# A change to a kernel

A Trainium2 kernel in Tile for eight cores. Each change is traced through the code before it is run; then its result is given, and at the end why.

## The inputs

From the reference program:

~~~python
kernel_name = 'mk_early_fusion_d1_tok_img768_r4_2cabc1'
~~~

The reference program's inputs, by name, type and shape, before any split over the cores:

~~~text
x: bfloat16 [8, 3, 96, 96]
txt: bfloat16 [8, 512, 192]
L0_tok_W: bfloat16 [192, 768]
L0_tok_b: bfloat16 [192]
L0_attn_Wq: bfloat16 [192, 192]
L0_attn_Wk: bfloat16 [192, 192]
L0_attn_Wv: bfloat16 [192, 192]
L0_attn_Wo: bfloat16 [192, 192]
L0_attn_gammas: bfloat16 [3]
L0_attn_gn_weight: bfloat16 [192]
L0_attn_gn_bias: bfloat16 [192]
L0_ffn_router_w: bfloat16 [16, 192]
L0_ffn_w1: bfloat16 [192, 3072]
L0_ffn_w2: bfloat16 [3072, 192]
~~~

## The kernel

This version passes the check below.

~~~python
import numpy as np
import ml_dtypes
from concourse import bass, mybir
from concourse.libnrt import get_dma_mask_from_physical, logical_to_physical_core_id, PhysicalAddress
BF = mybir.dt.bfloat16
F32 = mybir.dt.float32
AF = mybir.ActivationFunctionType
OP = mybir.AluOpType
AX = mybir.AxisListType
L = 548
NB = 5
D = 192
NW = 24
NP = 36
EPS = 1e-5
CA = 384
PS = bass.MemoryType.PSUM
def input_shard_spec():
    ax = ("core_a", "core_b", "hbm")
    return {"x": (ax, None, None, None), "txt": (ax, None, None)}
def _expert(w):
    return w if w < 8 else 8 + (w - 8) // 2
def kernel(tc, ins, outs):
    nc = tc.nc
    V, S, G, T, SP = nc.vector, nc.scalar, nc.gpsimd, nc.tensor, nc.sync
    out = outs[0]
    x = ins["x"]
    with (
        tc.tile_pool(name="const", bufs=1) as cp,
        tc.tile_pool(name="sb", bufs=3) as sb,
        tc.tile_pool(name="sbT", bufs=8) as sbT,
        tc.tile_pool(name="psS", bufs=3, space=PS) as psS,
        tc.tile_pool(name="psT", bufs=2, space=PS) as psT,
        tc.tile_pool(name="psO", bufs=1, space=PS) as psO,
        tc.tile_pool(name="psY", bufs=1, space=PS) as psY,
        tc.tile_pool(name="psX", bufs=1, space=PS) as psX,
    ):
        def bank(pool, dt=F32):
            return pool.tile([128, 512 if dt == F32 else 1024], dt, name="bank")
        ntmp = [0]
        def tmp(dt=F32):
            ntmp[0] += 1
            return bank((psO, psY)[ntmp[0] % 2], dt)
        def order(inst, prev):
            tc.add_manual_dep(inst.ins, prev.ins.name,
                              mybir.DependencyInfo(mybir.DependencyClass.NoSync, mybir.DependencyReason.DATA),
                              reason="order")
        pe_prev = [None]
        def pch(inst):
            if pe_prev[0] is not None:
                order(inst, pe_prev[0])
            pe_prev[0] = inst
            return inst
        ident = cp.tile([128, 128], BF, name="ident")
        h = cp.tile([128, NB, D], BF, name="h")
        hN = cp.tile([128, 4, D], BF, name="hN")
        wqk = cp.tile([128, 3, D], BF, name="wqk")
        wst = cp.tile([96, 2, 2, D], BF, name="wst")
        wtok = cp.tile([96, 2, 768], BF, name="wtok")
        patch = cp.tile([128, 768], BF, name="patch")
        patchT = cp.tile([128, 6, 128], BF, name="patchT")
        bb = cp.tile([NP, D], BF, name="bb")
        gam = cp.tile([128, 3], BF, name="gam")
        gnp = cp.tile([96, 2, 2], BF, name="gnp")
        rw = cp.tile([16, D], BF, name="rw")
        w1 = cp.tile([128, 2, 3072], BF, name="w1")
        w2 = cp.tile([128, NW, D], BF, name="w2")
        dist = cp.tile([128, L], F32, name="dist")
        dec = cp.tile([128, 3, L], F32, name="dec")
        sel = cp.tile([96, 2, 2, 96], BF, name="sel")
        vmask = cp.tile([128, 4, 128], BF, name="vmask")
        vone = cp.tile([128, 3 * 65], F32, name="vone")
        hd = lambda t: (96 * t + np.arange(96)) // 64
        sel_np = np.zeros((96, 2, 2, 96), np.float32)
        for t in range(2):
            for u in range(2):
                sel_np[:, t, u, :] = hd(t)[:, None] == hd(u)[None, :]
        vm_np = np.zeros((128, 4, 128), np.float32)
        for b in range(4):
            for i in range(5):
                if b < i:
                    vm_np[:, b, 36 + i] = 1.0
        vo_np = np.zeros((128, 3, 65), np.float32)
        vo_np[0:36, :, 64] = 1.0
        sel_d = nc.inline_tensor(sel_np.reshape(96, -1).astype(ml_dtypes.bfloat16), name="sel_c")
        vm_d = nc.inline_tensor(vm_np.reshape(128, -1).astype(ml_dtypes.bfloat16), name="vm_c")
        vo_d = nc.inline_tensor(vo_np.reshape(128, -1), name="vo_c")
        def wload(eng, k, name):
            eng.dma_start(out=wst[:, k, :, :], in_=ins[name][:, :].rearrange("(z p) d -> p z d", p=96))
        def xload(eng, i, c):
            eng.dma_start(out=patch[6 * i:6 * i + 6, 256 * c:256 * c + 256].rearrange("j (r q) -> j r q", r=16),
                          in_=x[0, c, 16 * i:16 * i + 16, :].rearrange("r (j q) -> j r q", q=16))
        S.preload_act_table_set("natural_log_exp_and_others")
        SP.dma_start(out=h[:, 0:4, :], in_=ins["txt"][0, :, :].rearrange("(p s) d -> p s d", s=4))
        SP.dma_start(out=wqk[:, 0, :], in_=ins["L0_attn_Wq"][0:128, :])
        SP.dma_start(out=wqk[:, 1, :], in_=ins["L0_attn_Wk"][0:128, :])
        SP.dma_start(out=wqk[0:64, 2, :], in_=ins["L0_attn_Wq"][128:192, :])
        SP.dma_start(out=wqk[64:128, 2, :], in_=ins["L0_attn_Wk"][128:192, :])
        wload(SP, 0, "L0_attn_Wv")
        S.dma_start(out=wtok[:], in_=ins["L0_tok_W"][:, :].rearrange("(z p) d -> p z d", p=96))
        G.memset(ident[:], 1.0)
        G.affine_select(out=ident[:], in_=ident[:], pattern=[[-1, 128]], compare_op=OP.is_equal,
                        fill=0.0, base=0, channel_multiplier=1)
        G.dma_start(out=gam[:], in_=ins["L0_attn_gammas"][:].partition_broadcast(128))
        G.iota(dist[:], pattern=[[1, L]], base=0, channel_multiplier=-1, allow_small_or_imprecise_dtypes=True)
        V.memset(patch[:], 0.0)
        V.memset(h[:, 4, :], 0.0)
        for n, (i, c) in enumerate([(i, c) for i in range(6) for c in range(3)]):
            xload(G if n % 5 in (1, 3) else SP, i, c)
        SP.dma_start(out=vmask[:].rearrange("p b c -> p (b c)"), in_=vm_d[:, :])
        SP.dma_start(out=bb[:], in_=ins["L0_tok_b"][:].partition_broadcast(NP))
        SP.dma_start(out=vone[:], in_=vo_d[:, :])
        wload(SP, 1, "L0_attn_Wo")
        SP.dma_start(out=hN[:, 0:2, :], in_=ins["txt"][0, 0:256, :].rearrange("(p s) d -> p s d", s=2))
        SP.dma_start(out=hN[:, 2:4, :], in_=ins["txt"][0, 256:512, :].rearrange("(s p) d -> p s d", p=128))
        SP.dma_start(out=rw[:], in_=ins["L0_ffn_router_w"][:, :])
        SP.dma_start(out=gnp[:, 0, :], in_=ins["L0_attn_gn_weight"][:].rearrange("(t p) -> p t", p=96))
        SP.dma_start(out=gnp[:, 1, :], in_=ins["L0_attn_gn_bias"][:].rearrange("(t p) -> p t", p=96))
        SP.dma_start(out=sel[:].rearrange("p a b c -> p (a b c)"), in_=sel_d[:, :])
        SP.dma_start(out=w1[:, 0, :], in_=ins["L0_ffn_w1"][0:128, :])
        SP.dma_start(out=w1[:, 1, :], in_=ins["L0_ffn_w1"][64:192, :])
        SP.dma_start(out=w2[:, 0:8, :], in_=ins["L0_ffn_w2"][0:1024, :].rearrange("(b p) d -> p b d", p=128))
        SP.dma_start(out=w2[:, 8:24, :].rearrange("p (b s) d -> p b s d", s=2),
                     in_=ins["L0_ffn_w2"][1024:3072, :].rearrange("(b p s) d -> p b s d", p=128, s=2))
        wT = cp.tile([96, 2, 576], BF, name="wT")
        woT = cp.tile([96, 2, D], BF, name="woT")
        rwT = cp.tile([128, 2, 16], BF, name="rwT")
        wtokT = cp.tile([128, 6, D], BF, name="wtokT")
        xn = cp.tile([128, NB, D], BF, name="xn")
        xnT = cp.tile([96, 2, 640], BF, name="xnT")
        qp = [cp.tile([128, 640], BF, name=f"qp{k}") for k in range(3)]
        kA = cp.tile([128, L], BF, name="kA")
        kB = cp.tile([128, L], BF, name="kB")
        va = cp.tile([128, NB, 3, 65], BF, name="va")
        wvp = cp.tile([96, 2, 3, 65], BF, name="wvp")
        lng = cp.tile([128, 3], F32, name="lng")
        epsb = cp.tile([128, 1], F32, name="epsb")
        onesm = cp.tile([128, 2], BF, name="onesm")
        oT = cp.tile([97, 2, 640], BF, name="oT")
        V.memset(epsb[:], EPS)
        V.memset(qp[0][64:128, :], 0.0)
        V.memset(qp[1][0:64, :], 0.0)
        V.memset(qp[2][0:64, :], 0.0)
        V.memset(qp[0][0:64, L:640], 0.0)
        V.memset(qp[1][64:128, L:640], 0.0)
        V.memset(qp[2][64:128, L:640], 0.0)
        V.memset(xnT[:, :, L:640], 0.0)
        G.memset(va[:, 0:4, :, 64:65], 1.0)
        G.memset(patchT[:], 0.0)
        G.memset(wvp[:, :, :, 64:65], 0.0)
        G.memset(rwT[0:64, 1, :], 0.0)
        G.memset(onesm[:], 1.0)
        G.memset(onesm[:, 1:2], 0.0)
        G.memset(onesm[0:NP, 1:2], 1.0)
        wd = [L - 128 * i for i in range(NB)]
        sd = [cp.tile([128, 3, wd[i] + 5], F32, name=f"sd{i}") for i in range(NB)]
        pw = [128 * (4 - i) + 128 for i in range(NB)]
        P = [cp.tile([128, 3, pw[i]], BF, name=f"P{i}") for i in range(NB)]
        for i in (3, 2, 1, 0, 4):
            G.memset(sd[i][:, :, wd[i]:wd[i] + 5], -1e30)
            if i:
                G.memset(sd[i][:, :, wd[i] + i:wd[i] + i + 1], 0.0)
            G.memset(P[i][:, :, wd[i] + 5:pw[i]], 0.0)
        st = cp.tile([128, NB, 6], F32, name="st")
        mv = cp.tile([128, NB, 2], F32, name="mv")
        rs = cp.tile([128, NB], F32, name="rs")
        def ln_stats(src, blocks, st, mv, rs):
            for b in blocks:
                V.bn_stats(out=st[:, b, :], in_=src(b))
                V.bn_aggr(out=mv[:, b, :], in_=st[:, b, :])
            b0, b1 = blocks[0], blocks[-1] + 1
            S.activation(out=rs[:, b0:b1], in_=mv[:, b0:b1, 1], func=AF.Ln, bias=epsb[:, 0:1])
            return S.activation(out=rs[:, b0:b1], in_=rs[:, b0:b1], func=AF.Exp, scale=-0.5)
        def ln_apply(eng, src, dst, b, mv, rs):
            return eng.tensor_scalar(out=dst[:, b, :], in0=src(b), scalar1=mv[:, b, 0:1], scalar2=rs[:, b:b + 1],
                              op0=OP.subtract, op1=OP.mult)
        hb = lambda b: h[:, b, :]
        rexp = ln_stats(hb, [0, 1, 2, 3], st, mv, rs)
        for t in range(2):
            pt = bank(psS, BF)
            for k in range(3):
                T.transpose(out=pt[0:96, 128 * k:128 * k + 128], in_=wqk[:, k, 96 * t:96 * t + 96], identity=ident[:])
            S.copy(out=wT[:, t, 0:384], in_=pt[0:96, 0:384])
        pt = tmp(BF)
        for t in range(2):
            for z in range(2):
                T.transpose(out=pt[0:96, 192 * t + 96 * z:192 * t + 96 * z + 96], in_=wst[:, 0, z, 96 * t:96 * t + 96],
                            identity=ident[0:96, 0:96])
        wvev = S.copy(out=wT[:, :, 384:576], in_=pt[0:96, 0:384].rearrange("d (t c) -> d t c", t=2))
        for b in range(4):
            lapply = ln_apply(V, hb, xn, b, mv, rs)
        for t in range(2):
            pt = bank(psT, BF)
            for b in range(4):
                xtr = T.transpose(out=pt[0:96, 128 * b:128 * b + 128], in_=xn[:, b, 96 * t:96 * t + 96], identity=ident[:])
            last_x = (V.tensor_copy if t else S.copy)(out=xnT[:, t, NP:L].rearrange("d (p s) -> d s p", s=4),
                                                      in_=pt[0:96, 0:512].rearrange("d (s p) -> d s p", s=4))
            if t == 0:
                xev = last_x
        for z in range(2):
            pt = tmp(BF)
            for k in range(3):
                for t in range(2):
                    order(T.transpose(out=pt[:, 192 * k + 96 * t:192 * k + 96 * t + 96],
                                      in_=wtok[:, t, 128 * (3 * z + k):128 * (3 * z + k) + 128],
                                      identity=ident[0:96, 0:96]), xtr)
            order(V.tensor_copy(out=wtokT[:, 3 * z:3 * z + 3, :], in_=pt[:, 0:576].rearrange("p (k d) -> p k d", k=3)), last_x)
        order(V.tensor_scalar(out=lng[:], in0=gam[:], scalar1=1e-18, scalar2=None, op0=OP.max), lapply)
        order(S.activation(out=lng[:], in_=lng[:], func=AF.Ln), wvev)
        for hh in range(3):
            order(S.activation(out=dec[:, hh, :], in_=dist[:], func=AF.Exp, scale=lng[:, hh:hh + 1]), xev)
        G.affine_select(out=dec[:, :, 0:128], in_=dec[:, :, 0:128], pattern=[[0, 3], [1, 128]], compare_op=OP.is_ge,
                        fill=0.0, base=0, channel_multiplier=-1)
        def qk(c0, c1):
            n = c1 - c0
            for g in range(3):
                pq = bank(psS) if n > 64 else tmp()
                for t in range(2):
                    T.matmul(out=pq[:, 0:n], lhsT=wT[:, t, 128 * g:128 * g + 128], rhs=xnT[:, t, c0:c1], start=t == 0, stop=t == 1)
                if g == 0:
                    V.tensor_scalar(out=qp[0][0:64, c0:c1], in0=pq[0:64, 0:n], scalar1=0.125, scalar2=None, op0=OP.mult)
                    V.tensor_scalar(out=qp[1][64:128, c0:c1], in0=pq[64:128, 0:n], scalar1=0.125, scalar2=None, op0=OP.mult)
                elif g == 1:
                    S.copy(out=kA[:, c0:c1], in_=pq[:, 0:n])
                else:
                    S.copy(out=kB[:, c0:c1], in_=pq[:, 0:n])
                    S.mul(out=qp[2][64:128, c0:c1], in_=pq[0:64, 0:n], mul=0.125)
        def vblk(b):
            pv = tmp()
            for t in range(2):
                T.matmul(out=pv[:, 0:D], lhsT=xnT[:, t, 128 * b:128 * b + 128], rhs=wT[:, t, 384:576], start=t == 0, stop=t == 1)
            (V.tensor_copy if b % 2 else S.copy)(out=va[:, b, :, 0:64], in_=pv[:, 0:D].rearrange("p (h e) -> p h e", h=3))
        qk(NP, L)
        for b in (3, 2, 1):
            vblk(b)
        for t in range(2):
            G.tensor_copy(out=wvp[:, t, :, 0:64], in_=wT[:, t, 384:576].rearrange("p (h e) -> p h e", h=3))
        G.memset(oT[96:97, 1, :], 1.0)
        px = bank(psX)
        pt = bank(psT, BF)
        for k in range(6):
            T.transpose(out=pt[:, 128 * k:128 * k + 128], in_=patch[:, 128 * k:128 * k + 128], identity=ident[:])
        V.tensor_copy(out=patchT[:, :, 0:NP], in_=pt[:, 0:768].rearrange("p (k c) -> p k c", k=6)[:, :, 0:NP])
        pe = tmp()
        for k in range(6):
            T.matmul(out=pe[:, 0:D], lhsT=patchT[:, k, :], rhs=wtokT[:, k, :], start=k == 0, stop=k == 5)
        V.tensor_tensor(out=h[0:NP, 4, :], in0=pe[0:NP, 0:D], in1=bb[:], op=OP.add)
        ln_stats(hb, [4], st, mv, rs)
        ln_apply(V, hb, xn, 4, mv, rs)
        pt = tmp(BF)
        for t in range(2):
            T.transpose(out=pt[0:96, 128 * t:128 * t + 128], in_=xn[:, 4, 96 * t:96 * t + 96], identity=ident[:])
        S.copy(out=xnT[:, :, 0:NP], in_=pt[0:96, 0:256].rearrange("d (t c) -> d t c", t=2)[:, :, 0:NP])
        vblk(0)
        pv = tmp()
        for b in range(4):
            T.matmul(out=pv[:, 0:195], lhsT=vmask[:, b, :], rhs=va[:, b, :, :].rearrange("p h e -> p (h e)"),
                     start=b == 0, stop=False)
        for t in range(2):
            T.matmul(out=pv[:, 0:195], lhsT=xnT[:, t, 512:640], rhs=wvp[:, t, :, :].rearrange("p h e -> p (h e)"),
                     start=False, stop=t == 1)
        V.tensor_tensor(out=va[:, 4, :, :].rearrange("p h e -> p (h e)"), in0=pv[:, 0:195], in1=vone[:], op=OP.add)
        qk(0, NP)
        pt = tmp(BF)
        for t in range(2):
            for z in range(2):
                T.transpose(out=pt[0:96, 192 * t + 96 * z:192 * t + 96 * z + 96],
                            in_=wst[:, 1, z, 96 * t:96 * t + 96], identity=ident[0:96, 0:96])
        S.copy(out=woT[:], in_=pt[0:96, 0:384].rearrange("d (t c) -> d t c", t=2))
        woP = cp.tile([96, 2, D], BF, name="woP")
        G.tensor_tensor(out=woP[:], in0=woT[:], in1=gnp[:, 0, :].unsqueeze(2).broadcast_to([96, 2, D]), op=OP.mult)
        pt = tmp(BF)
        for t in range(2):
            T.transpose(out=pt[:, 16 * t:16 * t + 16], in_=rw[:, 64 * t:64 * t + 128], identity=ident[0:16, 0:16])
        S.copy(out=rwT[:, 0, :], in_=pt[:, 0:16])
        S.copy(out=rwT[64:128, 1, :], in_=pt[64:128, 16:32])
        units = [(i, hh) for i in (3, 2, 1, 0, 4) for hh in range(3)]
        nms, pTs, pos = {}, {}, {}
        def stage_a(i, hh):
            w = wd[i]
            c0 = 128 * i
            if hh == 0:
                nms[i] = cp.tile([128, 4], F32, name=f"nm{i}")
            nm = nms[i]
            kk = kB if hh == 2 else kA
            parts = [(0, w)] if w <= 512 else [(0, 274), (274, w)]
            init = 0.0 if i else -3.0e38
            for z, (a0, a1) in enumerate(parts):
                sp_ = bank(psS)
                T.matmul(out=sp_[:, 0:a1 - a0], lhsT=qp[hh][:, c0:c0 + 128], rhs=kk[:, c0 + a0:c0 + a1], start=True, stop=True)
                k = hh if z == len(parts) - 1 else 3
                V.tensor_tensor_reduce(out=sd[i][:, hh, a0:a1], in0=sp_[:, 0:a1 - a0], in1=dec[:, hh, a0:a1], scale=1.0,
                                       scalar=init, op0=OP.mult, op1=OP.max, accum_out=nm[:, k:k + 1])
                init = nm[:, 3:4]
            V.tensor_scalar(out=nm[:, hh:hh + 1], in0=nm[:, hh:hh + 1], scalar1=-1.0, scalar2=None, op0=OP.mult)
            S.activation(out=P[i][:, hh, 0:w + 5], in_=sd[i][:, hh, :], func=AF.Exp, bias=nm[:, hh:hh + 1])
        def stage_b(i, hh):
            nj = NB - i
            pt = bank(psT, BF)
            for j in range(nj):
                T.transpose(out=pt[:, 128 * j:128 * j + 128], in_=P[i][:, hh, 128 * j:128 * j + 128], identity=ident[:])
            pT = sbT.tile([128, 640], BF, name="pT")
            (V.tensor_copy if hh == 1 else S.copy)(out=pT[:, 0:128 * nj], in_=pt[:, 0:128 * nj])
            pTs[i, hh] = pT
        def stage_c(i, hh):
            nj = NB - i
            if hh == 0:
                pos[i] = bank(psO)[:, 0:195].rearrange("p (h e) -> p h e", h=3)
            pov, pT = pos[i], pTs[i, hh]
            last = i == units[-1][0]
            ch = pch if last and hh == 2 else (lambda inst: inst)
            for j in range(nj):
                ch(T.matmul(out=pov[:, hh, :], lhsT=pT[:, 128 * j:128 * j + 128], rhs=va[:, i + j, hh, :], start=j == 0, stop=j == nj - 1))
            if hh < 2:
                return
            if last:
                warm(WARM[0])
            c0 = 128 * i
            rc = sb.tile([128, 3], F32, name="rc")
            V.reciprocal(out=rc[:], in_=pov[:, :, 64])
            ob = sb.tile([128, D], BF, name="ob")
            V.tensor_tensor(out=ob[:].rearrange("p (h e) -> p h e", h=3), in0=pov[:, :, 0:64],
                            in1=rc[:].unsqueeze(2).broadcast_to([128, 3, 64]), op=OP.mult)
            oq = sb.tile([128, D], BF, name="oq")
            (V if last else G).tensor_tensor(out=oq[:], in0=ob[:], in1=ob[:], op=OP.mult)
            mc = 1 if i == 4 else 0
            def sums(k, src):
                for t in range(2):
                    ch(T.matmul(out=px[0:96, 2 * t + k:2 * t + k + 1], lhsT=src[:, 96 * t:96 * t + 96], rhs=onesm[:, mc:mc + 1],
                                start=(i, k, t) == (units[0][0], 0, 0), stop=last, skip_group_check=True))
            def flip():
                ot = bank(psY, BF)[0:96, 0:256]
                for t in range(2):
                    ch(T.transpose(out=ot[:, 128 * t:128 * t + 128], in_=ob[:, 96 * t:96 * t + 96], identity=ident[:]))
                S.copy(out=oT[0:96, :, c0:c0 + 128], in_=ot.rearrange("d (t c) -> d t c", t=2))
            if last:
                sums(0, ob)
                sums(1, oq)
                flip()
            else:
                flip()
                sums(0, ob)
                sums(1, oq)
        WARM = (8, 4, 15, 24)
        wb = [None]
        def warm(n):
            if wb[0] is None:
                wb[0] = bank(psS)
            for _ in range(n):
                pch(T.matmul(out=wb[0][:, 0:128], lhsT=ident[:], rhs=ident[:], start=True, stop=True))
        LOOK = 6
        for u in units[:LOOK]:
            stage_a(*u)
        for n, u in enumerate(units):
            if n + LOOK < len(units):
                stage_a(*units[n + LOOK])
            stage_b(*u)
            if n:
                stage_c(*units[n - 1])
        stage_c(*units[-1])
        xn2 = cp.tile([128, NB, D], BF, name="xn2")
        xn2T = cp.tile([128, 2, 512], BF, name="xn2T")
        xn2P = cp.tile([128, 2, 128], BF, name="xn2P")
        h2p = cp.tile([NP, D], F32, name="h2p")
        gsum = cp.tile([96, 2, 2], BF, name="gsum")
        m2 = cp.tile([96, 2], F32, name="m2")
        ga = cp.tile([96, 2], F32, name="ga")
        gv = cp.tile([96, 2], F32, name="gv")
        gc = cp.tile([96, 2], BF, name="gc")
        woS = cp.tile([97, 2, D], BF, name="woS")
        st2 = cp.tile([128, NB, 6], F32, name="st2")
        mv2 = cp.tile([128, NB, 2], F32, name="mv2")
        rs2 = cp.tile([128, NB], F32, name="rs2")
        nmr = cp.tile([128, NB], F32, name="nmr")
        fT = cp.tile([128, 2, 128], BF, name="fT")
        G.memset(xn2[:, 4, :], 0.0)
        G.memset(fT[:], 0.0)
        G.memset(xn2P[:, :, NP:128], 0.0)
        acb = [bank(psT) for _ in range(2)]
        acc = [acb[b % 2][:, 256 * (b // 2):256 * (b // 2) + D] for b in range(4)]
        acc4 = px[:, 64:64 + D]
        for b in range(4):
            T.matmul(out=acc[b], lhsT=ident[:], rhs=hN[:, b, :], start=b < 2, stop=False, skip_group_check=True)
        RN = 1.0 / (64.0 * L)
        V.tensor_scalar(out=gsum[:].rearrange("p t k -> p (t k)"), in0=px[0:96, 0:4], scalar1=RN, scalar2=None, op0=OP.mult)
        pr = bank(psO)[:, 0:D]
        for t in range(2):
            pch(T.matmul(out=pr, lhsT=gnp[:, 1, t:t + 1].broadcast_to([96, 128]), rhs=woT[:, t, :], start=t == 0, stop=False,
                         skip_group_check=True))
        warm(WARM[1])
        pgv = px[0:96, 32:36].rearrange("p (u k) -> p u k", u=2)
        for u in range(2):
            for t in range(2):
                pch(T.matmul(out=pgv[:, u, :], lhsT=sel[:, t, u, :], rhs=gsum[:, t, :], start=t == 0, stop=t == 1))
        pch(T.matmul(out=acc4, lhsT=ident[:], rhs=h[:, 4, :], start=True, stop=False, skip_group_check=True))
        warm(WARM[2])
        S.activation(out=m2[:], in_=pgv[:, :, 0], func=AF.Square)
        for u in range(2):
            V.scalar_tensor_tensor(out=gv[:, u:u + 1], in0=pgv[:, u, 1:2], scalar=m2[:, u:u + 1], in1=m2[:, u:u + 1],
                                   op0=OP.max, op1=OP.subtract)
        S.activation(out=gv[:], in_=gv[:], func=AF.Ln, bias=epsb[0:96, 0:1])
        S.activation(out=gv[:], in_=gv[:], func=AF.Exp, scale=-0.5)
        igc = V.scalar_tensor_tensor(out=gc[:], in0=pgv[:, :, 0], scalar=-1.0, in1=gv[:], op0=OP.mult, op1=OP.mult)
        order(V.tensor_scalar(out=woS[0:96, 0, :], in0=woP[:, 0, :], scalar1=gv[:, 0:1], scalar2=None, op0=OP.mult), igc)
        S.mul(out=woS[0:96, 1, :], in_=woP[:, 1, :], mul=gv[:, 1:2])
        for t in range(2):
            pch(T.matmul(out=pr, lhsT=gc[:, t:t + 1].broadcast_to([96, 128]), rhs=woP[:, t, :], start=False, stop=t == 1,
                         skip_group_check=True))
        S.copy(out=woS[96:97, 1, :], in_=pr[96:97, :])
        for t in range(2):
            for b in range(4):
                ot = oT[0:96 + t, t, NP:L]
                ot = ot[:, 0:256].rearrange("d (p s) -> d s p", s=2)[:, b, :] if b < 2 else ot[:, 128 * b:128 * b + 128]
                pch(T.matmul(out=acc[b], lhsT=ot,
                             rhs=woS[0:96 + t, t, :], start=False, stop=t == 1, skip_group_check=True))
        for t in range(2):
            pch(T.matmul(out=acc4, lhsT=oT[0:96 + t, t, 0:128], rhs=woS[0:96 + t, t, :], start=False, stop=t == 1,
                         skip_group_check=True))
        warm(WARM[3])
        def rstd(b0, b1, n=128):
            S.activation(out=rs2[0:n, b0:b1], in_=mv2[0:n, b0:b1, 1], func=AF.Ln, bias=epsb[0:n, 0:1])
            return S.activation(out=rs2[0:n, b0:b1], in_=rs2[0:n, b0:b1], func=AF.Exp, scale=-0.5)
        rexp = []
        for p in range(2):
            for b in (2 * p, 2 * p + 1):
                order(V.bn_stats(out=st2[:, b, :], in_=acc[b]), igc)
            for b in (2 * p, 2 * p + 1):
                agg = V.bn_aggr(out=mv2[:, b, :], in_=st2[:, b, :])
            rexp.append(rstd(2 * p, 2 * p + 2))
        for p in range(2):
            b = 2 * p + 1
            i = V.scalar_tensor_tensor(out=nmr[:, b:b + 1], in0=mv2[:, b, 0:1], scalar=-1.0, in1=rs2[:, b:b + 1], op0=OP.mult, op1=OP.mult)
            order(i, agg)
            i = V.tensor_scalar(out=xn2[:, b - 1, :], in0=acc[b - 1], scalar1=mv2[:, b - 1, 0:1], scalar2=rs2[:, b - 1:b],
                                op0=OP.subtract, op1=OP.mult)
            if p == 0:
                order(V.bn_stats(out=st2[0:NP, 4, :], in_=acc4[0:NP, :]), i)
                V.bn_aggr(out=mv2[0:NP, 4, :], in_=st2[0:NP, 4, :])
            i = S.activation(out=xn2[:, b, :], in_=acc[b], func=AF.Identity, bias=nmr[:, b:b + 1], scale=rs2[:, b:b + 1])
            order(i, rexp[1])
        ex4 = rstd(4, 5, NP)
        for b in range(4):
            pt = bank(psS, BF)
            for t in range(2):
                pch(T.transpose(out=pt[:, 128 * t:128 * t + 128], in_=xn2[:, b, 64 * t:64 * t + 128], identity=ident[:]))
            xev = (S.copy if b == 2 else V.tensor_copy)(out=xn2T[:, :, 128 * b:128 * b + 128],
                                                       in_=pt[:, 0:256].rearrange("d (t c) -> d t c", t=2))
        cscrB = nc.dram_tensor("cscrB", [16, NP], BF)
        cscrA = nc.dram_tensor("cscrA", [8, 512], BF)
        combA = cp.tile([128, 16, 512], BF, name="combA")
        combB = cp.tile([128, 16, NP], BF, name="combB")
        def router(lhs, nb, early, lg, pc):
            lg = lg.rearrange("p (b e) -> p b e", b=nb)
            for k in range(nb):
                for t in range(2):
                    pch(T.matmul(out=lg[:, k, :], lhsT=lhs(t, k), rhs=rwT[:, t, :], start=t == 0, stop=t == 1,
                                 skip_group_check=True))
            yield
            m8 = cp.tile([128, nb, 8], F32, name=f"m8{nb}")
            th = cp.tile([128, nb, 16], F32, name=f"th{nb}")
            dn = cp.tile([128, nb, 16], F32, name=f"dn{nb}")
            mr = cp.tile([128, nb, 16], F32, name=f"mr{nb}")
            cb = cp.tile([128, 192], BF, name=f"cb{nb}")
            sm = cp.tile([128, nb], F32, name=f"sm{nb}")
            G.memset(cb[:], 0.0)
            for k in range(nb):
                V.max(out=m8[:, k, :], in_=lg[:, k, :])
            V.tensor_tensor(out=th[:], in0=lg, in1=m8[:, :, 0:1].broadcast_to([128, nb, 16]), op=OP.subtract)
            ex = S.activation(out=th[:], in_=th[:], func=AF.Tanh, scale=0.5)
            order(ex, gtab())
            for k in range(nb):
                V.match_replace(out=mr[:, k, :], in_to_replace=m8[:, k, :], in_values=lg[:, k, :], imm_value=-3.0e38)
            V.tensor_tensor(out=mr[:], in0=mr[:], in1=lg, op=OP.is_lt)
            V.tensor_scalar(out=dn[:], in0=th[:], scalar1=-1.0, scalar2=1.0, op0=OP.mult, op1=OP.add)
            V.reciprocal(out=dn[:], in_=dn[:])
            V.scalar_tensor_tensor(out=mr[:], in0=th[:], scalar=1.0, in1=mr[:], op0=OP.add, op1=OP.mult)
            th = dn
            for k in range(nb):
                V.tensor_tensor_reduce(out=mr[:, k, :], in0=mr[:, k, :], in1=th[:, k, :], scale=1.0, scalar=0.0,
                                       op0=OP.mult, op1=OP.add, accum_out=sm[:, k:k + 1])
            V.reciprocal(out=sm[:], in_=sm[:])
            icb = V.tensor_tensor(out=cb[:, 0:16 * nb].rearrange("p (b e) -> p b e", b=nb), in0=mr[:],
                            in1=sm[:].unsqueeze(2).broadcast_to([128, nb, 16]), op=OP.mult)
            yield ex
            if early:
                pc = bank(psO, BF)
                for k in range(nb):
                    pch(T.transpose(out=pc[:, 128 * k:128 * k + 128], in_=cb[:, 16 * k:16 * k + 128], identity=ident[:]))
                n = 128 * nb
            else:
                n = NP
                pch(T.matmul(out=pc, lhsT=cb[:, 0:128], rhs=ident[:, 0:n], start=True, stop=True, skip_group_check=True))
            cT = cp.tile([16, n], BF, name=f"cT{nb}")
            yield cT, V.tensor_copy(out=cT[:], in_=pc[0:16, 0:n])
        gt = []
        def gtab():
            if not gt:
                gt.append(S.preload_act_table_set("gelu_apprx_tanh_and_others"))
                order(gt[0], ex4)
            return gt[0]
        lgb = bank(psO)
        rA = router(lambda t, k: xn2T[:, t, 128 * k:128 * k + 128], 4, True,
                    lgb[:, 0:64], None)
        next(rA)
        lnp = V.tensor_scalar(out=xn2[0:NP, 4, :], in0=acc4[0:NP, :], scalar1=mv2[0:NP, 4, 0:1], scalar2=rs2[0:NP, 4:5],
                              op0=OP.subtract, op1=OP.mult)
        osb = cp.tile([128, NB, D], BF, name="osb")
        hT = [cp.tile([128, 512], BF, name=f"hT{w}") for w in range(NW)]
        hP = [cp.tile([128, 12, NP], BF, name=f"hP{k}") for k in range(2)]
        seq6 = [{'S': psS, 'Y': psY, 'X': psX, 'O': psO}[c] for c in 'SSSYSSOSYSSOSYSSOSYSXSOS']
        nph = [0]
        def w1c(w, t):
            if w < 8:
                return lambda r0, r1: w1[r0:r1, t, 128 * w:128 * w + 128]
            e, s = (w - 8) // 2, (w - 8) % 2
            return lambda r0, r1: w1[r0:r1, t, 1024 + 256 * e:1280 + 256 * e].rearrange("p (q s) -> p q s", s=2)[:, :, s]
        def wide(w, out, rhs, start):
            t = w % 2
            pch(T.matmul(out=out, lhsT=w1c(w, t)(0, 128), rhs=rhs[:, t, :], start=start, stop=False, skip_group_check=True))
        def half(w, out, rhs):
            t = 1 - w % 2
            r0 = 64 * t
            pch(T.matmul(out=out, lhsT=w1c(w, t)(r0, r0 + 64), rhs=rhs[r0:r0 + 64, t, :], start=False, stop=True,
                         skip_group_check=True))
        ORD = list(range(8, NW)) + list(range(8))
        def up(g, after=None, mid=None, at=4):
            ws = ORD[4 * g:4 * g + 4]
            ph = {}
            for z, w in enumerate(ws):
                ph[w] = bank(seq6[nph[0] % len(seq6)])
                nph[0] += 1
                wide(w, ph[w][:], xn2T, True)
                if mid is not None and z == at - 1:
                    mid()
            for w in ws:
                half(w, ph[w][:], xn2T)
            for w in ws:
                gi = gl[g] = S.activation(out=hT[w][:], in_=ph[w][:], func=AF.Gelu_apprx_tanh)
                order(gi, gtab())
                if after is not None:
                    order(gi, after)
        glast = {}
        gl = {}
        def gate(g, after=None):
            for z, w in enumerate(ORD[4 * g:4 * g + 4]):
                eng = G if z == 3 and g < 5 else V
                i = eng.tensor_tensor(out=hT[w][:], in0=hT[w][:], in1=combA[:, _expert(w), :], op=OP.mult)
                if eng in glast:
                    order(i, glast[eng])
                glast[eng] = i
                if after is not None and eng is V:
                    order(i, after)
        def down(zs, blocks):
            for z in zs:
                w = ORD[z]
                for b in blocks:
                    pch(T.matmul(out=acc[b], lhsT=hT[w][:, 128 * b:128 * b + 128], rhs=w2[:, w, :],
                                 start=False, stop=z == NW - 1, skip_group_check=True))
        exA = next(rA)
        up(0, exA)
        cc = []
        up(1, mid=lambda: cc.append(next(rA)), at=2)
        cTA, _ = cc[0]
        order(lnp, _)
        order(V.tensor_copy(out=h2p[:], in_=acc4[0:NP, :]), lnp)
        for k in range(8, 16):
            if k == 11:
                SP.dma_start(out=cscrA[:, :], in_=cTA[0:8, :])
            SP.dma_start(out=combA[:, k, :], in_=cTA[k:k + 1, :].unsqueeze(1).broadcast_to([1, 128, 512]))
        for k in (0, 4):
            SP.dma_start(out=combA[:, k:k + 4, :].rearrange("p e c -> p (e c)"),
                         in_=cscrA[k:k + 4, :].rearrange("r c -> (r c)").partition_broadcast(128))
        ptp = px[:, 384:384 + 2 * NP].rearrange("p (u c) -> p u c", u=2)
        def patch_t():
            for t in range(2):
                pch(T.matmul(out=ptp[:, t, :], lhsT=xn2[:, 4, 64 * t:64 * t + 128], rhs=ident[:, 0:NP], start=True, stop=True,
                             skip_group_check=True))
        patch_t()
        V.tensor_copy(out=xn2P[:, :, 0:NP], in_=ptp)
        rP = router(lambda t, k: xn2P[:, t, :], 1, False, px[:, 256:272], px[:, 320:320 + NP])
        up(2)
        next(rP)
        order(next(rP), gl[1])
        gate(0)
        gate(1)
        down(range(0, 4), (0, 1))
        cT = []
        up(3, mid=lambda: cT.append(next(rP)[0]))
        SP.dma_start(out=cscrB[:, :], in_=cT[0][:])
        SP.dma_start(out=combB[:].rearrange("p e c -> p (e c)"), in_=cscrB[:, :].rearrange("e c -> (e c)").partition_broadcast(128))
        gate(2)
        down(range(4, 8), (0, 1))
        up(4)
        gate(3)
        down(range(8, 12), (0, 1))
        up(5)
        gate(4)
        gate(5)
        down(range(12, NW), (0, 1))
        V.tensor_copy(out=osb[:, 0, :], in_=acc[0])
        S.copy(out=osb[:, 1, :], in_=acc[1])
        php = [bank(psY), bank(psS)]
        for w in range(NW):
            wide(w, php[w % 2][:, NP * (w // 2):NP * (w // 2) + NP], xn2P[:, :, 0:NP], w < 2)
        for w in range(NW):
            half(w, php[w % 2][:, NP * (w // 2):NP * (w // 2) + NP], xn2P[:, :, 0:NP])
        for k in range(2):
            S.activation(out=hP[k][:].rearrange("p w c -> p (w c)"), in_=php[k][:, 0:12 * NP], func=AF.Gelu_apprx_tanh)
            V.tensor_tensor(out=hP[k][:, 0:4, :], in0=hP[k][:, 0:4, :],
                            in1=combB[:, 0:8, :].rearrange("p (e k) c -> p e k c", k=2)[:, :, k, :], op=OP.mult)
            V.tensor_tensor(out=hP[k][:, 4:12, :], in0=hP[k][:, 4:12, :], in1=combB[:, 8:16, :], op=OP.mult)
        pf = bank(psX)
        def down_patch(ws):
            for w in ws:
                for c in range(2):
                    pch(T.matmul(out=pf[:, NP * c:NP * c + NP], lhsT=w2[:, w, 64 * c:64 * c + 128], rhs=hP[w % 2][:, w // 2, :],
                                 start=w == 0 and c == 0, stop=w == NW - 1, skip_group_check=True))
        down(range(NW), (2,))
        S.copy(out=osb[:, 2, :], in_=acc[2])
        down(range(NW), (3,))
        V.tensor_copy(out=osb[:, 3, :], in_=acc[3])
        down_patch(range(NW))
        S.copy(out=fT[:, :, 0:NP], in_=pf[:, 0:2 * NP].rearrange("p (c k) -> p c k", c=2))
        po = bank(psS)
        for c in range(2):
            pch(T.matmul(out=po[:, 128 * c:128 * c + 128 - 64 * c], lhsT=fT[:, c, :], rhs=ident[:, 64 * c:128], start=c == 0, stop=True,
                         skip_group_check=True))
        V.tensor_tensor(out=osb[0:NP, 4, :], in0=po[0:NP, 0:D], in1=h2p[:], op=OP.add)
        pieces = [(0, 2), (2, 3), (3, 4), (4, 5)]
        rows = [NP if b0 == 4 else 128 * (b1 - b0) for b0, b1 in pieces]
        ev = [cp.tile([128, 8, 2 * D], BF, name="ev0"), cp.tile([128, 8, D], BF, name="ev2"),
              nc.dram_tensor("ev3", [8, 128, D], BF), nc.dram_tensor("ev4", [8, NP, D], BF)]
        every = [e[:] for e in ev[0:2]] + [e[:, :, :] for e in ev[2:4]]
        with tc.collective(replica_groups=[list(range(8))], shared_outs=every, sems=len(pieces)) as cc:
            for arm in tc.SwitchCoreId([mybir.EngineType.Pool, mybir.EngineType.SP], n=128):
                rank = arm.logical % 8
                phys = [logical_to_physical_core_id(arm.logical - rank + r, arm.node_id_4) for r in range(8)]
                if rank:
                    pa = PhysicalAddress.from_phys(phys[0], node_id=arm.node_id_4)
                    mask = get_dma_mask_from_physical(phys[rank], phys[0])
                    for k, (b0, b1) in enumerate(pieces):
                        n = NP if b0 == 4 else 128
                        dst = ev[k][:, rank, :] if k < 2 else ev[k][rank, :, :]
                        cc.remote_dma(dst, osb[0:n, b0:b1, :].rearrange("p b d -> p (b d)"),
                                      remote_sem=cc.sems[k], pid=pa.pnc, routing_id=pa.rid, dma_engine_mask=mask)
                else:
                    cc.wait_entry_barrier(synchronizes=every)
                    tot = sum(bin(get_dma_mask_from_physical(phys[r], phys[0])).count("1") for r in range(1, 8))
                    for k, (b0, b1) in enumerate(pieces):
                        n = NP if b0 == 4 else 128
                        t0 = 0 if b0 == 4 else NP + 128 * b0
                        t1 = t0 + rows[k]
                        q = 4 if b0 == 4 else 16
                        SP.dma_start(out=out[0, t0:t1, :].rearrange("(p b) d -> p b d", p=n), in_=osb[0:n, b0:b1, :])
                        cc.wait_inc(cc.sems[k], tot, acquire=[every[k]])
                        if k < 2:
                            SP.dma_start(out=out[1:8, t0:t1, :].rearrange("r (p s) d -> p r (s d)", p=128), in_=ev[k][:, 1:8, :])
                        else:
                            SP.dma_start(out=out[1:8, t0:t1, :].rearrange("r (q t) d -> r q (t d)", q=q),
                                         in_=ev[k][1:8, :, :].rearrange("r (q t) d -> r q (t d)", q=q))
~~~

## The check

Each version is built for the chip and then run in the instruction-level simulator with its race detector on. The run must end, and the outputs must be finite and agree with the reference within bounds. A version can fail by a data race, a semaphore race, a deadlock, NaN or inf, wrong values, a read of memory that it has not written, or a refusal by the build. The simulator fills memory that was never written with NaN and refuses most reads of bytes that still belong to an earlier tile. Tile gives a tile its slot at its first write; tiles of one tag take their slots in the order in which the code first writes them, while other ready work may be reordered; a deadlock over slots is found when the kernel is built. The race detector takes semaphore waits and drains, with what follows from them, as order. Queue order serves between TensorE's matmuls and transposes, except in the row-tile case below; on another engine it does not order a compute instruction's write after an earlier compute instruction's read, whatever the distance. It also counts as data races, when nothing orders them, two engines on one PSUM bank and 32-partition quadrant, reads included; two matmuls from different row tiles of one tiling mode into one bank and quadrant; and two Pool instructions in which different Q7 cores both read or both write the same 16 partitions, the cores being counted from each operand's start partition. A wait on an engine's compute instruction covers its earlier compute instructions. Most reads of SBUF or PSUM bytes last written under another tensor's name are refused, padding included.

## Change 1, to the kernel above

~~~diff
--- before.py
+++ after.py
@@ -470,8 +470,8 @@
             order(ex, gtab())
             for k in range(nb):
                 V.match_replace(out=mr[:, k, :], in_to_replace=m8[:, k, :], in_values=lg[:, k, :], imm_value=-3.0e38)
-            V.tensor_tensor(out=mr[:], in0=mr[:], in1=lg, op=OP.is_lt)
-            V.tensor_scalar(out=dn[:], in0=th[:], scalar1=-1.0, scalar2=1.0, op0=OP.mult, op1=OP.add)
+            lt = V.tensor_tensor(out=mr[:], in0=mr[:], in1=lg, op=OP.is_lt)
+            order(V.tensor_scalar(out=dn[:], in0=th[:], scalar1=-1.0, scalar2=1.0, op0=OP.mult, op1=OP.add), lt)
             V.reciprocal(out=dn[:], in_=dn[:])
             V.scalar_tensor_tensor(out=mr[:], in0=th[:], scalar=1.0, in1=mr[:], op0=OP.add, op1=OP.mult)
             th = dn
@@ -483,7 +483,6 @@
                             in1=sm[:].unsqueeze(2).broadcast_to([128, nb, 16]), op=OP.mult)
             yield ex
             if early:
-                pc = bank(psO, BF)
                 for k in range(nb):
                     pch(T.transpose(out=pc[:, 128 * k:128 * k + 128], in_=cb[:, 16 * k:16 * k + 128], identity=ident[:]))
                 n = 128 * nb
@@ -500,14 +499,12 @@
             return gt[0]
         lgb = bank(psO)
         rA = router(lambda t, k: xn2T[:, t, 128 * k:128 * k + 128], 4, True,
-                    lgb[:, 0:64], None)
+                    lgb[:, 0:64], px[:, 256:512].bitcast(BF))
         next(rA)
-        lnp = V.tensor_scalar(out=xn2[0:NP, 4, :], in0=acc4[0:NP, :], scalar1=mv2[0:NP, 4, 0:1], scalar2=rs2[0:NP, 4:5],
-                              op0=OP.subtract, op1=OP.mult)
         osb = cp.tile([128, NB, D], BF, name="osb")
         hT = [cp.tile([128, 512], BF, name=f"hT{w}") for w in range(NW)]
         hP = [cp.tile([128, 12, NP], BF, name=f"hP{k}") for k in range(2)]
-        seq6 = [{'S': psS, 'Y': psY, 'X': psX, 'O': psO}[c] for c in 'SSSYSSOSYSSOSYSSOSYSXSOS']
+        seq6 = [{'S': psS, 'Y': psY, 'X': psX, 'O': psO}[c] for c in 'SSSYOSSSYOSSSYOSSSYOSSSO']
         nph = [0]
         def w1c(w, t):
             if w < 8:
@@ -523,7 +520,7 @@
             pch(T.matmul(out=out, lhsT=w1c(w, t)(r0, r0 + 64), rhs=rhs[r0:r0 + 64, t, :], start=False, stop=True,
                          skip_group_check=True))
         ORD = list(range(8, NW)) + list(range(8))
-        def up(g, after=None, mid=None, at=4):
+        def up(g, after=None, mid=None, at=4, defer=False):
             ws = ORD[4 * g:4 * g + 4]
             ph = {}
             for z, w in enumerate(ws):
@@ -534,13 +531,19 @@
                     mid()
             for w in ws:
                 half(w, ph[w][:], xn2T)
-            for w in ws:
-                gi = gl[g] = S.activation(out=hT[w][:], in_=ph[w][:], func=AF.Gelu_apprx_tanh)
-                order(gi, gtab())
+            gs = [(w, ph[w]) for w in ws]
+            if not defer:
+                gelus(gs, after)
+            return gs
+        def gelus(gs, after=None):
+            for w, p in gs:
+                gi = S.activation(out=hT[w][:], in_=p[:], func=AF.Gelu_apprx_tanh)
+                order(gi, glp[0] if glp else gtab())
+                glp[:] = [gi]
                 if after is not None:
                     order(gi, after)
+        glp = []
         glast = {}
-        gl = {}
         def gate(g, after=None):
             for z, w in enumerate(ORD[4 * g:4 * g + 4]):
                 eng = G if z == 3 and g < 5 else V
@@ -559,8 +562,10 @@
         exA = next(rA)
         up(0, exA)
         cc = []
-        up(1, mid=lambda: cc.append(next(rA)), at=2)
+        up(1, mid=lambda: cc.append(next(rA)), at=3)
         cTA, _ = cc[0]
+        lnp = V.tensor_scalar(out=xn2[0:NP, 4, :], in0=acc4[0:NP, :], scalar1=mv2[0:NP, 4, 0:1], scalar2=rs2[0:NP, 4:5],
+                              op0=OP.subtract, op1=OP.mult)
         order(lnp, _)
         order(V.tensor_copy(out=h2p[:], in_=acc4[0:NP, :]), lnp)
         for k in range(8, 16):
@@ -578,14 +583,18 @@
         patch_t()
         V.tensor_copy(out=xn2P[:, :, 0:NP], in_=ptp)
         rP = router(lambda t, k: xn2P[:, t, :], 1, False, px[:, 256:272], px[:, 320:320 + NP])
-        up(2)
+        gs = up(2, defer=True)
+        gelus(gs[0:2])
         next(rP)
-        order(next(rP), gl[1])
+        exP = next(rP)
+        order(exP, glp[0])
+        gelus(gs[2:4], exP)
         gate(0)
         gate(1)
+        cT = []
+        up(3)
         down(range(0, 4), (0, 1))
-        cT = []
-        up(3, mid=lambda: cT.append(next(rP)[0]))
+        cT.append(next(rP)[0])
         SP.dma_start(out=cscrB[:, :], in_=cT[0][:])
         SP.dma_start(out=combB[:].rearrange("p e c -> p (e c)"), in_=cscrB[:, :].rearrange("e c -> (e c)").partition_broadcast(128))
         gate(2)
~~~

### Trace

1. Hunks in order.
- Router: the `is_lt` result is named `lt`, and the `tensor_scalar` into `dn` gets an `order` edge on it. Both are on V.
- Router, `early` arm: `pc = bank(psO, BF)` is gone, so `pc` is the parameter.
- Call of `rA`: `pc` becomes `px[:, 256:512].bitcast(BF)`. The early `lnp` is removed.
- `seq6` becomes `SSSYOSSSYOSSSYOSSSYOSSSO`, with no X.
- `up` gains `defer`. `gelus` is new, with the chain `glp`; `gl` is removed.
- `up(1)`: `at` goes from 2 to 3. `lnp` is now made after `cTA`.
- `up(2)` is deferred: two gelus, the patch router's tanh, then two gelus. `up(3)` has no `mid`, `down(0..4)` follows it, and the third `next(rP)` comes after that.

2. The `lt` edge. `is_lt` reads `mr` and `lg` and needs the `match_replace` results. `dn` reads `th` after tanh. Could the edge close a cycle? `is_lt` depends on nothing that comes from `dn`, since the `scalar_tensor_tensor` on `mr` is later. Both are V, so a NoSync edge suits. No cycle arises.

3. Shape of the new `pc`. `px` is `[128, 512]` F32, one 2 KiB bank. Columns 256:512 are 256 words per partition, which is 512 BF elements. Trips: k=0 writes 0:128, k=1 128:256, k=3 384:512. The source for k=3 is `cb[:, 48:176]` within 192 columns, and `cb` is memset to zero before. The output dtype BF equals the input dtype, as the Trainium skill's PSUM page asks of a transpose. Each run of 128 elements is even and starts on a word boundary (byte 1024 + 256k), so pairs land at their own addresses. The copy reads `pc[0:16, 0:512]`, all just written, under the tile `px`.

4. Who else lives in the `px` bank? Sums sit in columns 0:4, `pgv` in 32:36, `acc4` in 64:256. The PSUM page says a 2-byte transpose clears the bank's bits as `first_mm` does, but not the data. Question: does `acc4` still accumulate when the bits are cleared? Its last write is the `oT` pair with `stop=t == 1`, and that stands before the router's transposes in the `pch` chain. `pgv` and the sums ended earlier still. So cleared bits meet no open group, and `acc4`'s data stays for `lnp` and `h2p`.

5. Collisions on that bank. V reads `acc4` in `bn_stats` before the transposes; V reads `pc`, `acc4` (lnp), `acc4` (h2p) after them; then `patch_t` writes 384:456. All go through one tile `px`, so Tile orders each pair of two engines within the bank by semaphores. `patch_t` overlaps the old `pc` bytes, and the copy into `cT` is an earlier traced read, so it is waited on. Later `lg` at 256:272 and `pc` at 320:356 use `start=True` on their first matmuls. Between the two `lg` matmuls no other `px` write stands in the `pch` chain.

6. `lnp` moved. It writes `xn2[0:36, 4, :]`; the first reader is `patch_t`, which is emitted after it. The G memset of `xn2[:, 4, :]` comes before. `mv2` and `rs2` for block 4 are ready through `ex4`. Formerly `order(lnp, _)` named a later-emitted copy; now it names an earlier one. That edge is simpler.

7. Slots by `seq6`, four per `up`: up0 S S S Y, up1 O S S S, up2 Y O S S, up3 S Y O S, up4 S S Y O, up5 S S S O. The count is 4×5+4 = 24. Within one `up`, at most three S, one Y and one O are held before the halves and gelus, so psS with 3 buffers and psY and psO with 1 suffice.

8. First O. up1's O waits for `lgb`. Its readers are `max`, the subtraction, `match_replace` and `is_lt`, all before `exA`'s yield and none depending on up1. The removed BF `pc` in psO takes one wait away. up1's S tiles need up0's gelus, which follow `exA`. With `at=3`, the transposes of `cb` stand after the third wide, which needs up0's second S gelu. None of those gelus needs `cT` or `combA`. No circle.

9. Deferral, the middle trips. up2's Y waits for up0's Y, its O for up1's O, its S S for up1's first two S. Gelus for Y and O are issued; then the rP matmuls run in the `pch` chain after up2's halves; `exP` is ordered after the O gelu; the S S gelus follow `exP`. Does any PE instruction that `exP` needs sit behind a slot freed only by those last two gelus? up3's S waits for up1's third S, its Y and O for up2's first two gelus, its last S for up2's first S. All of up3 is emitted after the rP matmuls that feed `exP`. So PE reaches them first.

10. `down(0..4)` after `up(3)`. It needs `gate(0)`, hence `combA`, whose DMAs depend on `cTA` only. The third `next(rP)` then writes `px[:, 320:356]`, and `cT` feeds `cscrB` and `combB`, read only at the `hP` products. The accumulators `acc[0]` and `acc[1]` receive the same set of z, with `stop` at z=23.

11. Last trip. up5 takes S S S O; `php` takes psY after up4's Y gelu and one psS. `pf = bank(psX)` waits for `px`, whose last reader is the `cT` copy of rP, well earlier. With X out of `seq6`, psX has only this successor.

12. Names. `glp` is assigned before the first `up(0)`. The first gelu takes `gtab()`, later ones the previous gelu, and `glp[:] = [gi]` keeps the last. `gl` has no remaining reader. `exP` comes after `next(rP)` twice, and the third yield gives the pair whose `[0]` is taken. The generator order matches.

13. Tables. Tanh for rP runs between gelus, after the gelu set preload through `order(ex, gtab())` and the chain. The Tanh and gelu functions and the set are those already in use, so no switch is introduced.

14. Weighing. The riskiest new access is the transposes into `px[:, 256:512]` while `acc4` is still to be read by `lnp` and for `h2p`. It is closed by `acc4`'s finished group, by transposes clearing bits rather than data, and by Tile's ordering within the bank of one tile. The remaining doubt is the builder's handling of `bitcast` on a sliced view, which the printed lines do not show. The forecast is a pass.

Verdict before the run: it passes the check (chance of passing: 83 in 100).

### Result

The version passed the check.

## Why change 1 passed

A near version deadlocked:

~~~text
concourse.bass_interp.DeadlockException: Deadlock detected!
Core 0, ins I-854, InstTensorScalarPtr from kernel.py::504 deadlocked waiting for instruction I-937, InstTensorCopy from kernel.py::493 to start in instruction I-854
Core 0, ins I-932, InstMatmult from kernel.py::487 deadlocked waiting for instruction I-854, InstTensorScalarPtr from kernel.py::504 to complete in instruction I-932
Core 0, ins I-933, InstMatmult from kernel.py::487 deadlocked waiting for instruction I-854, InstTensorScalarPtr from kernel.py::504 to complete in instruction I-933
[cut]
~~~

From that version to this one:

~~~diff
--- before.py
+++ after.py
@@ -502,6 +502,4 @@
                     lgb[:, 0:64], px[:, 256:512].bitcast(BF))
         next(rA)
-        lnp = V.tensor_scalar(out=xn2[0:NP, 4, :], in0=acc4[0:NP, :], scalar1=mv2[0:NP, 4, 0:1], scalar2=rs2[0:NP, 4:5],
-                              op0=OP.subtract, op1=OP.mult)
         osb = cp.tile([128, NB, D], BF, name="osb")
         hT = [cp.tile([128, 512], BF, name=f"hT{w}") for w in range(NW)]
@@ -567,4 +565,6 @@
         up(1, mid=lambda: cc.append(next(rA)), at=3)
         cTA, _ = cc[0]
+        lnp = V.tensor_scalar(out=xn2[0:NP, 4, :], in0=acc4[0:NP, :], scalar1=mv2[0:NP, 4, 0:1], scalar2=rs2[0:NP, 4:5],
+                              op0=OP.subtract, op1=OP.mult)
         order(lnp, _)
         order(V.tensor_copy(out=h2p[:], in_=acc4[0:NP, :]), lnp)
~~~

The place where it could most easily have broken is `px`, one bank that now holds `acc4` in columns 64:256 and the early router's `pc` in 256:512. Tile's per-bank tracking within a tensor orders accesses by two engines in the order traced, even though the bytes differ. In the near version `lnp`, a read of `acc4`, was made right after the first `next(rA)`, before the transposes into `pc`. The transposes therefore waited for `lnp`, the copy into `cT` read the transposes' output, and `order(lnp, _)` made `lnp` wait for that copy: a circle.

The message shows the first two waits: I-854, the removed `lnp`, waits for the TensorCopy I-937 to start, and the matmults I-932 and I-933 (the transposes) wait for I-854. The last link, the copy needing the transposes, is in the code: it reads `pc[0:16, 0:n]`.

This version makes `lnp` after `cTA, _ = cc[0]`, so the transposes are traced before it and `order(lnp, _)` points back to an earlier instruction. In the kernel before change 1 the early `lnp` was safe because `pc = bank(psO, BF)` lay outside `px`. The deciding rule comes from the code's trace order with Tile's same-bank serialization, confirmed by the message.

On a chip. No chip run of this version is shown, and a pass in the simulator leaves that open.

The trace in hindsight. The forecast was right. Step 5 decided it, by putting the `lnp` read of `acc4` after the transposes, and step 6 by noting of the copy in `order(lnp, _)` that "now it names an earlier one". Neither step said that the old placement would now close a circle, because `pc` had moved into the bank that `lnp` reads; "That edge is simpler" stops short of that. The recounts hold: 24 letters in `seq6`, byte 1024 + 256k for the transposes, words 320:356 for the patch `pc`. Step 14 left the builder's handling of `bitcast` on a slice as an unseen matter; the pass settles it for the build and simulator.

To carry over. When a PSUM output moves into a bank that another tensor view shares, check every reader of that bank traced before the new write for a manual ordering edge to something that follows the write.
